# A change to a kernel

A Trainium2 kernel in Tile. Each change is traced through the code before it is run; then its result is given, and at the end why.

## The inputs

The reference program's inputs, by name, type and shape:

~~~text
x: float32 [32, 128, 128]
ctx_1024: float32 [32, 128, 128]
L0_attn_qn_w: float32 [128]
L0_attn_qn_b: float32 [128]
L0_attn_q_w: float32 [128, 128]
L0_attn_q_b: float32 [128]
L0_attn_kvn_w: float32 [128]
L0_attn_kvn_b: float32 [128]
L0_attn_kv_w: float32 [128, 256]
L0_attn_kv_b: float32 [256]
L0_attn_out_w: float32 [128, 128]
L0_attn_out_b: float32 [128]
L0_attn_ln_w: float32 [8]
L0_attn_ln_b: float32 [8]
L0_attn_rh_w: float32 [128, 1]
L0_attn_rh_b: float32 [1]
L0_xattn_w_kv: float32 [128, 2048]
L0_xattn_w_q: float32 [128, 1024]
L0_xattn_w_out1: float32 [1024, 128]
L0_xattn_w_out2: float32 [128, 128]
L0_xattn_gamma: float32 [128]
L0_ffn_router_weight: float32 [16, 128]
L0_ffn_e_bias: float32 [16]
L0_ffn_gate_w: float32 [16, 64, 128]
L0_ffn_up_w: float32 [16, 64, 128]
L0_ffn_down_w: float32 [16, 128, 64]
L0_ffn_sh_gate_w: float32 [128, 128]
L0_ffn_sh_up_w: float32 [128, 128]
L0_ffn_sh_down_w: float32 [128, 128]
L1_attn_w_qkv: float32 [384, 128]
L1_attn_w_out: float32 [128, 128]
L1_attn_sorf_signs: float32 [16, 4, 3, 64]
L1_attn_sorf_scales: float32 [16, 4, 64]
L1_xattn_w_q: float32 [128, 128]
L1_xattn_b_q: float32 [128]
L1_xattn_w_k: float32 [128, 128]
L1_xattn_b_k: float32 [128]
L1_xattn_w_v: float32 [128, 128]
L1_xattn_b_v: float32 [128]
L1_xattn_w_o: float32 [128, 128]
L1_xattn_b_o: float32 [128]
L1_ffn_gate_w: float32 [16, 128]
L1_ffn_expert_bias: float32 [16]
L1_ffn_w1: float32 [16, 128, 128]
L1_ffn_w2: float32 [16, 128, 128]
L1_ffn_w3: float32 [16, 128, 128]
L1_ffn_sw1: float32 [128, 128]
L1_ffn_sw2: float32 [128, 128]
L1_ffn_sw3: float32 [128, 128]
~~~

## The kernel

This version passes the check below. Parts that the changes do not touch are left out, as marked.

~~~python
from contextlib import ExitStack, contextmanager
import numpy as np
import concourse.bass as bass
import concourse.tile as tile
from concourse import mybir
from concourse._compat import with_exitstack
F32 = mybir.dt.float32
I32 = mybir.dt.int32
AF = mybir.ActivationFunctionType
ALU = mybir.AluOpType
AX = mybir.AxisListType
B, S, D = 32, 128, 128
T = B * S
GB = 4
GT = GB * S
NG = T // GT
NH, HD = 16, 8
XC, XD = 8, 64
E = 16
BIG = 1e30
def _constants():
# ... lines 22 to 47 left out
    pair, part = (p % HD) // 2, p % 2
# ... lines 49 to 57 left out
def _swap(w):
    return w.reshape(*w.shape[:-1], -1, 2)[..., ::-1].reshape(w.shape)
def _layout(i):
    col = lambda v: np.asarray(v).reshape(128, 1)
    rows = lambda v, n: np.broadcast_to(np.asarray(v).reshape(1, -1), (128, n))
    chunks = lambda w: w.reshape(-1, 128, w.shape[-1]).transpose(1, 0, 2).reshape(128, -1)
    i = {k: np.asarray(v) for k, v in i.items()}
    kvw, kvb = i["L0_attn_kv_w"], i["L0_attn_kv_b"]
    xkv = i["L0_xattn_w_kv"]
# ... lines 67 to 72 stand in the diff
            "qn_w": col(i["L0_attn_qn_w"]),
            "qn_b": col(i["L0_attn_qn_b"]),
            "kvn_w": col(i["L0_attn_kvn_w"]),
# ... lines 76 to 107 left out
            "tiles": rows(128 * np.arange(8, dtype=np.float32), 8),
# ... lines 109 to 130 left out
        "w0f": {
            "r": i["L0_ffn_router_weight"].T,
            "g": i["L0_ffn_gate_w"].reshape(1024, 128).T,
            "u": i["L0_ffn_up_w"].reshape(1024, 128).T,
            "d": chunks(i["L0_ffn_down_w"].transpose(0, 2, 1).reshape(1024, 128)),
# ... lines 136 to 141 stand in the diff
        "w1f": {
            "r": i["L1_ffn_gate_w"].T,
            "gud": np.stack(
# ... lines 145 to 156 left out
def _spans(pieces):
    out, at = {}, 0
# ... lines 159 to 163 left out
    def __init__(self, tile_, spans):
        self.tile, self.spans = tile_, spans
# ... lines 166 to 172 left out
def general_decoder(ctx: ExitStack, tc: tile.TileContext, ins, spans, out: bass.AP):
    nc = tc.nc
    res = ctx.enter_context(tc.tile_pool(name="res", bufs=1))
    st = ctx.enter_context(tc.tile_pool(name="st", bufs=4))
    psum = ctx.enter_context(tc.tile_pool(name="psum", bufs=1, space=bass.MemoryType.PSUM))
    def sm(shape, name):
        return psum.tile(shape, F32, name=name, tag="sm", bufs=3)
    def sc(shape, name):
        return psum.tile(shape, F32, name=name, tag="sc", bufs=5)
    mm = nc.tensor.matmul
    def load(name, eng, tag=None):
        n = ins[name].shape[1]
        t = res.tile([128, n], F32, name="in_" + name, tag=tag or name)
        eng.dma_start(out=t, in_=ins[name])
        return _Pieces(t, spans[name])
    x = [res.tile([128, GT], F32, name=f"x{g}") for g in range(NG)]
    cx = [res.tile([128, GT], F32, name=f"ctx{g}") for g in range(NG)]
# ... lines 190 to 192 left out
    K = load("const", nc.sync)
# ... lines 194 to 196 left out
    W0X = load("w0x", nc.sync, "wide")
    load_groups(cx, ins["ctx"], nc.sync)
    W0F = load("w0f", nc.sync)
    W1A = load("w1a", nc.sync)
    W1X = load("w1x", nc.sync)
    ident = K["ident"]
    ones = res.tile([128, 128], F32, name="ones")
# ... lines 204 to 209 left out
        tiles = [res.tile(shape, F32, name=f"{name}{k}") for k in range(n)]
        for t in tiles:
            fill(t)
        turn = [0]
# ... lines 214 to 229 left out
        for _ in range(3):
# ... lines 231 to 240 left out
        mm(pc, lhsT=K["center"], rhs=src, start=True, stop=True)
# ... lines 242 to 255 left out
        _, ve = variance(sq, GB, 1e-5)
# ... lines 257 to 262 left out
    def rep(ap, n, at):
        ap = ap.unsqueeze(at)
        shape = list(ap.shape)
        shape[at] = n
        return ap.to_broadcast(shape)
    def values8(src, w, b):
        pv = sm([128, NH, HD], "pval")
        mm(pv, lhsT=src[:, bass.ts(b, S)], rhs=w, start=True, stop=True)
# ... lines 271 to 275 left out
        mm(po, lhsT=w, rhs=aT, start=True, stop=True)
# ... lines 277 to 289 left out
    def grouped(head, per=GB):
        made = {}
        def get(u):
            for h in (u // per, (u + 1) // per):
                if h not in made and h < NG * GB // per:
                    made[h] = head(h)
            return made[u // per]
        return get
    def attention8(wk, head, w_v, bv, scale, finish):
        made, aTs = grouped(head), {}
# ... lines 300 to 347 left out
        wk = phase("l0a")
# ... lines 349 to 450 left out
        wk = phase("l0x")
# ... lines 452 to 485 left out
        made, aTs = grouped(head, HB), {}
        halves = [slice(64 * r, 64 * r + 64) for r in range(2)]
# ... lines 488 to 589 left out
    NBR = 8
    def pick(v, n, k, desc):
        m = v.shape[1]
        eq = st.tile([128, m, n], F32, name=f"eq{n}", bufs=2)
        top = st.tile([128, m], F32, name=f"top{n}", bufs=2)
        for _ in range(k):
            nc.vector.tensor_reduce(top, v, AX.X, ALU.max)
            nc.vector.tensor_tensor(eq, v, rep(top, n, 2), ALU.is_equal)
            nc.vector.tensor_tensor(eq, eq, rep(desc, m, 1), ALU.mult)
            nc.vector.tensor_reduce(top, eq, AX.X, ALU.max)
            nc.vector.tensor_tensor(eq, eq, rep(top, n, 2), ALU.is_equal)
            nc.vector.scalar_tensor_tensor(v, eq, -BIG, v, ALU.mult, ALU.add)
    def picked(v):
        nc.vector.tensor_scalar(v, v, -0.1 * BIG, None, ALU.is_lt)
# ... lines 604 to 609 left out
        pairs = wk.tile([128, NBR * 4, 6], F32, name="pairs", bufs=2)
        for d, at in ((1, 0), (2, 3), (3, 5)):
            w = 4 - d
            nc.vector.tensor_tensor(pairs[:, :, at : at + w], v4[:, :, 0:w], v4[:, :, d:4], ALU.add)
        gs = wk.tile([128, NBR, 4], F32, name="gs", bufs=2)
# ... lines 615 to 621 left out
        den = st.tile([128, NBR], F32, name="den")
# ... lines 623 to 625 left out
        comb = wk.tile([128, NBR, E], F32, name="comb", bufs=2)
# ... lines 627 to 637 left out
        top = st.tile([128, NBR], F32, name="rtop")
# ... lines 639 to 641 left out
        den = st.tile([128, NBR], F32, name="den")
        nc.vector.tensor_reduce(den, v, AX.X, ALU.add)
        nc.vector.reciprocal(den, den)
        comb = wk.tile([128, NBR, E], F32, name="comb", bufs=2)
# ... lines 646 to 648 left out
        wk = phase(tag)
        nch = E // per
# ... lines 651 to 653 left out
        hs = [wk.tile([128, GT], F32, name=f"hx{g}", bufs=1) for g in range(NG)]
# ... lines 655 to 689 left out
                sg = wk.tile([128, GT], F32, name="sg", bufs=3)
# ... lines 691 to 708 left out
        wk = phase("l1a")
# ... lines 710 to 714 left out
        mm(p1, lhsT=had, rhs=w1, start=True, stop=True)
# ... lines 716 to 718 left out
        mm(p2, lhsT=had[:, 0:NF], rhs=w2, start=True, stop=True)
# ... lines 720 to 786 left out
        wk = phase("l1x")
# ... lines 788 to 807 left out
    def phase(name):
        return phases[-1].enter_context(tc.tile_pool(name=name, bufs=2, reuse_waits="tile"))
# ... lines 810 to 824 left out
def fast_decoder(ctx: ExitStack, tc: tile.TileContext, ins, spans, out: bass.AP):
    nc = tc.nc
    res = ctx.enter_context(tc.tile_pool(name="res", bufs=1))
    st = ctx.enter_context(tc.tile_pool(name="st", bufs=4))
    edge = ctx.enter_context(tc.tile_pool(name="edge", bufs=1, reuse_waits="tile"))
# ... lines 830 to 834 left out
    sm, sc, sums, quad = (of_psum(tag) for tag in ("sm", "sc", "sums", "quad"))
    last = [None]
    def mm(*args, **kw):
        last[0] = nc.tensor.matmul(*args, **kw)
# ... lines 839 to 845 left out
    def load(name, eng, pool=None):
        n = ins[name].shape[1]
        t = (pool or res).tile([128, n], F32, name="in_" + name, bufs=1)
        eng.dma_start(out=t, in_=ins[name])
        return _Pieces(t, spans[name])
    x = [res.tile([128, GB, D], F32, name=f"x{g}") for g in range(NG)]
    cx = [res.tile([128, GT], F32, name=f"ctx{g}") for g in range(NG)]
# ... lines 853 to 857 left out
    K = load("few", nc.sync)
    F = load("fast", nc.sync, res0)
    ident = K["ident"]
    WIDE = ins["w0x"].shape[1] + ins["w0f"].shape[1]
    def load_wide(eng, *names):
        t = res.tile([128, WIDE], F32, name="wide")
        at, out = 0, []
# ... lines 865 to 872 left out
    (W0X, load_w0x), (W0F, load_w0f), _ = load_wide(nc.sync, "w0x", "w0f")
# ... lines 874 to 894 left out
    halves = {}
    for e in (-0.5, 0.5):
        halves[e] = res.tile([128, 1], F32, name=f"half{len(halves)}")
# ... lines 898 to 907 left out
        tiles = [pool.tile(shape, F32, name=f"{name}{k}", bufs=1) for k in range(n)]
        for t in tiles:
            fill(t)
        turn = [0]
# ... lines 912 to 930 left out
        for _ in range(3):
# ... lines 932 to 948 left out
        parts = st.tile([128, n, 6], F32, name=f"parts{n}")
# ... lines 950 to 955 left out
    def normed(wk, g, mv, r, n=None, second=nc.gpsimd):
        if n is None:
            n = wk.tile([128, GB, D], F32, name="xn", bufs=2)
# ... lines 959 to 965 left out
        pt = sm([128, GB, S], "pxn")
        for b in range(GB):
            nc.tensor.transpose(pt[:, b, :], n[:, b, :], ident)
        pt = pt.rearrange("p b s -> p (b s)")
# ... lines 970 to 987 left out
    def rep(ap, n, at):
        ap = ap.unsqueeze(at)
        shape = list(ap.shape)
        shape[at] = n
        return ap.to_broadcast(shape)
# ... lines 993 to 1008 left out
    def pieces(stage, k):
        made = stage(k)
        if made is not None:
            yield from made
    def steps(*stages, between=(), as_written=None, others=()):
# ... lines 1014 to 1023 left out
        def one(s):
# ... lines 1025 to 1040 left out
            for several in now:
                several = list(several)
# ... lines 1043 to 1056 left out
        for s in range(end if as_written is None else as_written):
            one(s)
        if as_written is not None:
            engines = {getattr(mybir.EngineType, name) for name in ("PE", "DVE", "Activation", "Pool", *others)}
            with tc.manual_schedule(engines=engines):
# ... lines 1062 to 1067 stand in the diff
        AT_BUFS = 2 if checked else 1
        spread = with_ones(wk, 3)
        def weights(u):
            g, b = divmod(u, GB)
            tok = bass.ts(b, S)
            v, qb, k = made[g]
# ... lines 1074 to 1080 left out
            for n in range(2):
                e.append(wk.tile([128, 8, S], F32, name="e", bufs=E_BUFS))
# ... lines 1083 to 1113 left out
        mm(p, lhsT=bv.to_broadcast([128, 128]), rhs=w, start=True, stop=True)
# ... lines 1115 to 1121 left out
        NQ = 3 * D + 1
        spare = wk.tile([128, 8, S], F32, name="e", bufs=E_BUFS).rearrange("p h s -> p (h s)")
        spare = spare[:, 0 : D + 2 * NQ]
# ... lines 1125 to 1127 left out
        raw = fused["w"]
# ... lines 1129 to 1133 left out
        mm(pw, lhsT=fused["center"], rhs=wf, start=True, stop=False)
# ... lines 1135 to 1148 left out
        mm(pm, lhsT=halves[0.5].to_broadcast([128, 128]), rhs=most, start=True, stop=True)
# ... lines 1150 to 1152 left out
        factors, xn, hs, backs, ys, sqs, made = {}, {}, {}, {}, {}, {}, {}
# ... lines 1154 to 1241 left out
        stages = norms, scaled, biased, turn_in, project, head_means, head_squares, head_norms, turn
        return *stages, *attention8(wk, scale, made, F["o0"], False)
    def l0_xattn(wk):
        scale = float(XD**-0.5)
        HB = 2
        HT = HB * S
        halves = [slice(64 * r, 64 * r + 64) for r in range(2)]
        dram = ctx.enter_context(tc.tile_pool(name="l0xd", bufs=3, space=bass.MemoryType.DRAM))
        factors, xn, hs, made, es, vs, avs, recs, shares, o1s, outs = ({} for _ in range(11))
# ... lines 1251 to 1257 left out
        def project(name, w, some=range(0, XC, 2), early=False):
# ... lines 1259 to 1383 left out
    def first_layers(after):
        wk = phase("l0", attention_psum)
        norms, scaled, biased, turn_in, project, head_means, head_squares, head_norms, turn, *stages = l0_attn(wk, load_others)
        weights, average, finish = stages
# ... lines 1388 to 1391 left out
        first = lambda stage: lambda g: stage(wk, g)
# ... lines 1393 to 1401 left out
        steps(
# ... lines 1403 to 1431 left out
            between=[
# ... lines 1433 to 1445 left out
                (lambda _: choose(0, 5), 30, 1, 11),
                (filled, 17, 1, NT // 4),
            ],
# ... lines 1449 to 1473 stand in the diff
        pl = sm([128, 2 * S], "logits")
        for c, rows in enumerate(quarters):
            mm(pl[rows], lhsT=r, rhs=sources[c // 2][:, bass.ts(c % 2, 2 * S)], start=True, stop=True)
        t = wk.tile([128, GT], F32, name=name, bufs=2)[:, 0 : 2 * S]
        nc.scalar.copy(t, pl)
        pt = sm([128, 2, S], "plogits")
# ... lines 1480 to 1486 stand in the diff
        v = wk.tile([128, NBR, E], F32, name="v", bufs=1)
        nc.vector.tensor_tensor(v, s, rep(P["e_bias"], NBR, 1), ALU.add)
        yield
        v4 = v.rearrange("p b (q e) -> p (b q) e", e=4)
        pairs = wk.tile([128, NBR * 4, 6], F32, name="pairs", bufs=1)
        for d, at in ((1, 0), (2, 3), (3, 5)):
            w = 4 - d
            nc.vector.tensor_tensor(pairs[:, :, at : at + w], v4[:, :, 0:w], v4[:, :, d:4], ALU.add)
            yield
# ... lines 1496 to 1508 stand in the diff
        den = st.tile([128, NBR], F32, name="den")
        nc.vector.tensor_reduce(den, v, AX.X, ALU.add)
        yield
        nc.vector.tensor_scalar(den, den, 1e-20, None, ALU.add)
        yield
        nc.vector.reciprocal(den, den)
        yield
        comb = wk.tile([128, NBR, E], F32, name="comb", bufs=1)
# ... lines 1517 to 1519 left out
    def greatest(v):
        t = st.tile([128, NBR, E], F32, name=f"eq{E}", bufs=2)
        best, same = t[:, :, 0:8], t[:, :, 8:12]
        for b in range(NBR):
            nc.vector.max(best[:, b], v[:, b])
            if b % 2:
                yield
        nc.vector.tensor_tensor(same, best[:, :, 0:4], best[:, :, 1:5], ALU.is_equal)
        some = off[:, 0 : 4 * NBR].rearrange("p (b k) -> p b k", k=4)
        nc.vector.tensor_tensor(some, some, same, ALU.add)
        yield
        return best
    def route_softmax(lg, wk):
# ... lines 1533 to 1538 left out
        best = yield from greatest(v)
# ... lines 1540 to 1545 left out
        top = st.tile([128, NBR], F32, name="rtop")
# ... lines 1547 to 1552 left out
        den = st.tile([128, NBR], F32, name="den")
        nc.vector.tensor_reduce(den, v, AX.X, ALU.add)
        yield
        nc.vector.reciprocal(den, den)
        yield
        comb = wk.tile([128, NBR, E], F32, name="comb", bufs=1)
# ... lines 1559 to 1565 stand in the diff
        groups = lambda n: range(n * NBR // GB, (n + 1) * NBR // GB)
        xn, hs, combs, choices, weights, shares = {}, {}, {}, {}, {}, {}
        def norm(wk, g):
            xn[g] = yield from norm_factors(g)
# ... lines 1570 to 1576 stand in the diff
            lg = logits(wk, W.wider("r", 32), [hs[g] for g in groups(n)], "xn")
            choices[n] = route(lg, n)
# ... lines 1579 to 1588 stand in the diff
            if n not in combs:
                choose(n)
            comb = combs.pop(n)
            pt = sm([128, S], "pct")
            nc.tensor.transpose(pt, comb.rearrange("p b e -> p (b e)"), ident)
            cT = wk.tile([128, GT], F32, name="xn", bufs=2)[:, 0:S]
            nc.scalar.copy(cT, pt)
            for i, g in enumerate(groups(n)):
                weights[g] = dram.tile([E, GT], F32, name="combined")
                dst = bass.AP(weights[g].tensor, weights[g].offset, [[S, GB], [GT, E], [1, S]])
                nc.sync.dma_start(out=dst, in_=cT[bass.ts(i, GB * E), :])
        def fetch(wk, g):
            cd = weights.pop(g)
            shares[g] = []
            for c in range(0, nch, NS):
                t = wk.tile([128, NS, GT], F32, name="share", bufs=16 // NS)
                shares[g].append(t)
                rows = 128 // per
# ... lines 1607 to 1702 stand in the diff
            self.pool_of_owners = wk
        def two_wide(self):
            return (t.rearrange("p (k b e) -> p k b e", k=4, e=E) for t in self.wide())
# ... lines 1706 to 1716 stand in the diff
            yield
            v = edge.tile([128, NBR, E], F32, name="v", bufs=1)
            nc.vector.tensor_tensor(v, s, rep(P["expert_bias"], NBR, 1), ALU.add)
            yield
            best = yield from greatest(v)
            ones, t = self.two_wide()
            self.ones[n] = ones, t
# ... lines 1724 to 1726 left out
            mask = self.masks[n] = by_rows.tile([128, NBR + 1, E], F32, name="mask", bufs=1)
# ... lines 1728 to 1730 left out
            raw = self.parts[n] = by_rows.tile([128, 4, NBR], F32, name="parts", bufs=len(SETS))
# ... lines 1732 to 1736 left out
            top = st.tile([128, NBR], F32, name="rtop")
# ... lines 1738 to 1742 left out
            den = st.tile([128, NBR], F32, name="den")
            nc.vector.tensor_reduce(den, by_batch, AX.X, ALU.add)
            nc.vector.reciprocal(den, den)
            yield
            nc.vector.tensor_tensor(raw, raw, rep(den, 4, 1), ALU.mult)
        def placed(self, n):
            mask, (ones, picked) = self.masks.pop(n), self.ones.pop(n)
            pp = sm([128, NBR + 1, E], "places")
# ... lines 1751 to 1757 stand in the diff
            tiles = by_rows.tile([128, E], F32, name="expert_tiles", bufs=1)
            small = self.square()
            t = small[:, :, 0:8]
            nc.vector.tensor_tensor(t, rep(pos[:, NBR], 8, 2), rep(self.C["tiles"], E, 1), ALU.is_gt)
            yield
            nc.vector.tensor_reduce(tiles, t, AX.X, ALU.add)
            yield
            ends = by_rows.tile([128, E], F32, name="expert_ends", bufs=1)
            t = small
            nc.vector.tensor_tensor(t, rep(K["desc16"], E, 1), rep(K["desc16"], E, 2), ALU.is_ge)
# ... lines 1768 to 1782 left out
            slots = by_rows.tile([128, 4, NBR], F32, name="slots", bufs=1)
# ... lines 1784 to 1797 left out
            of = self.of[n] = by_rows.tile([128, 1], F32, name="of", bufs=1)
            nc.vector.tensor_reduce(of, ends, AX.X, ALU.add)
            nc.vector.tensor_scalar(of, of, E - 1.0, None, ALU.min)
        def owned(self, n):
            pt = sm([1, S], "powner")
            nc.tensor.transpose(pt, self.of.pop(n), ident)
            self.owners[n] = self.pool_of_owners.tile([1, S], I32, name=f"owner{n}", bufs=1)
            nc.vector.tensor_copy(self.owners[n], pt)
        def way_out(self, n, some):
# ... lines 1807 to 1819 stand in the diff
        wk = phase(tag, mixture_psum)
        tables.later(wk)
        made = stages[-1]
        hs, choices, shares, NS = made["hs"], made["choices"], {}, made["NS"]
        xn, places, parts, owners = tables.xn, tables.places, tables.parts, tables.owners
        factors, held, ys, sgs, outs = ({} for _ in range(5))
        of_set = lambda n: range(n * NBR // GB, (n + 1) * NBR // GB)
        def norm(g):
            factors[g] = yield from norm_factors_by_vector(g)
        def scaled(g):
            xn[g] = wk.tile([128, GB, D], F32, name="xr", bufs=2)
            yield from normed(wk, g, *factors.pop(g), xn[g], nc.vector)
        def turn(g):
            hs[g] = wk.tile([128, GT], F32, name="hx", bufs=2)
# ... lines 1834 to 1840 left out
        def routing(n):
            lg = logits(wk, W.wider("r", 32), [hs[g] for g in of_set(n)], "turned")
            choices[n] = tables.route(lg, n)
            next(choices[n])
        def chosen(n):
            yield from choices.pop(n)
# ... lines 1847 to 1855 left out
            xq = wk.tile([128, 4, D], F32, name="rows", bufs=3)
# ... lines 1857 to 1861 left out
                w = wk.tile([128, 3, S], F32, name="row_weights", bufs=12)
# ... lines 1863 to 1869 left out
        def rows_turned(n, q):
            xq, ws = held[n, q]
            pt = sm([128, 4, S], "prows")
            for j in range(4):
                nc.tensor.transpose(pt[:, j], xq[:, j], ident)
            h = wk.tile([128, 4, S], F32, name="hrows", bufs=2)
            nc.scalar.copy(h, pt)
            e = owner(n, 4 * q + 3, mybir.EngineType.Activation)
            here = W["gud"].rearrange("p (e f) -> p e f", e=E)[:, bass.ds(e, 1), :]
            nc.scalar.copy(ws[3].rearrange("p k f -> p (k f)"), here.rearrange("p e f -> p (e f)"))
            held[n, q] = h, ws
        def rows_up(n, q):
            h, ws = held[n, q]
            pg, pu = sc([128, 4, S], "pg"), sc([128, 4, S], "pu")
            for i, p in enumerate((pg, pu)):
                for j, w in enumerate(ws):
                    mm(p[:, j], lhsT=w[:, i], rhs=h[:, j], start=True, stop=True)
            sg = wk.tile([128, 4, S], F32, name="sgrows", bufs=2)
            nc.scalar.activation(sg, pg, AF.Silu)
            nc.vector.tensor_tensor(sg, sg, pu, ALU.mult)
            held[n, q] = sg, ws
        def rows_down(n, q):
            sg, ws = held.pop((n, q))
            py = sm([128, 4, D], "pyrows")
            for j, w in enumerate(ws):
                mm(py[:, j], lhsT=sg[:, j], rhs=w[:, 2], start=True, stop=True)
            y = wk.tile([128, 4, D], F32, name="yrows", bufs=2)
            nc.scalar.copy(y, py)
            nc.scalar.dma_start(out=four_tiles(rows_out[n], q), in_=y)
        def way_back(n, u):
            outs[n, u] = wk.tile([128, 4, D], F32, name="back", bufs=3)
            for k in range(4):
                nc.gpsimd.indirect_dma_start(
                    out=outs[n, u][:, k],
                    out_offset=None,
                    in_=rows_out[n],
                    in_offset=bass.IndirectOffsetOnAxis(ap=places[n][:, k, u : u + 1], axis=0),
                )
        def added(n, u):
            xb = x[n * NBR // GB + u // GB][:, u % GB, :]
            t = outs.pop((n, u))
            for k in range(4):
                nc.vector.scalar_tensor_tensor(xb, t[:, k], parts[n][:, k, u : u + 1], xb, ALU.mult, ALU.add)
# ... lines 1913 to 1919 left out
            sg = sgs[g, c] = wk.tile([128, GT], F32, name="sg", bufs=4)
# ... lines 1921 to 1936 left out
        dense = [(g, c) for g in range(NG) if g * GB // NBR not in SETS for c in range(E + 1)]
# ... lines 1938 to 1945 left out
        END = NQ + Q + 1
# ... lines 1947 to 1955 left out
        waiting = []
        def ups(s):
            for item in at.get(s, ()):
                chunk_up(*item)
                waiting.append(item)
                yield
                if len(at[s]) > 1 and len(waiting) > 2:
                    chunk_down(*waiting.pop(0))
                    yield
        def downs(s):
            while len(waiting) > (2 if s < Q or END <= s < LAST - 3 else 0):
                chunk_down(*waiting.pop(0))
                yield
        def each(stage, keys):
            return lambda k: stage(*keys[k])
        def several(stage, keys):
            def run(_):
                for k in keys:
                    yield from pieces(stage, k)
            return run
# ... lines 1976 to 2240 left out
    mixture_psum = {"sm": 2, "sc": 4, "sums": 2}
    attention_psum = {"sm": 4, "quad": 1}
    E_BUFS = 6
    def phase(name, banks=plain_psum):
        kinds.clear()
        kinds.update(banks)
        space = bass.MemoryType.PSUM
        psums.append(
            phases[-1].enter_context(tc.tile_pool(name=name + "p", bufs=1, space=space, reuse_waits="tile"))
        )
        return phases[-1].enter_context(tc.tile_pool(name=name, bufs=2, reuse_waits="tile"))
    @contextmanager
    def scope():
        with ExitStack() as stack:
# ... lines 2255 to 2272 stand in the diff
        with scope():
# ... lines 2274 to 2291 stand in the diff
        last_layer("l1f", W1F, mixture1, of_expert, tables)
    bad = nc.values_load(
        flag[0:1, 0:1], min_val=0, max_val=1, skip_runtime_bounds_check_because="a comparison made it"
    )
    return bad
def tile_decoder(tc: tile.TileContext, ins, spans, out: bass.AP):
    bad = fast_decoder(tc, ins, spans, out)
    with tc.If(bad > 0):
        general_decoder(tc, ins, spans, out)
def kernel(**inputs):
    import concourse.bacc as _bacc
    from concourse.bass_utils import run_bass_kernel_spmd as _run
    pieces = {"const": _constants(), **_layout(inputs)}
# ... lines 2305 to 2320 left out
~~~

## The check

Each version is built for the chip and then run in the instruction-level simulator with its race detector on. The run must end, and the outputs must be finite and agree with the reference within bounds. A version can fail by a data race, a semaphore race, a deadlock, NaN or inf, wrong values, a read of memory that it has not written, or a refusal by the build. The simulator fills memory that was never written with NaN and refuses most reads of bytes that still belong to an earlier tile. Tile gives a tile its slot at its first write; tiles of one tag take their slots in the order in which the code first writes them, while other ready work may be reordered; a deadlock over slots is found when the kernel is built. The race detector takes semaphore waits and drains, with what follows from them, as order. Queue order serves between TensorE's matmuls and transposes, except in the row-tile case below; on another engine it does not order a compute instruction's write after an earlier compute instruction's read, whatever the distance. It also counts as data races, when nothing orders them, two engines on one PSUM bank and 32-partition quadrant, reads included; two matmuls from different row tiles of one tiling mode into one bank and quadrant; and two Pool instructions in which different Q7 cores both read or both write the same 16 partitions, the cores being counted from each operand's start partition. A wait on an engine's compute instruction covers its earlier compute instructions. Most reads of SBUF or PSUM bytes last written under another tensor's name are refused, padding included.

## Change 1, to the kernel above

~~~diff
--- before.py
+++ after.py
@@ -67,6 +67,8 @@
     qkv = i["L1_attn_w_qkv"].T
     q1, k1, v1 = qkv[:, :128], qkv[:, 128:256], qkv[:, 256:]
     signs, scales = i["L1_attn_sorf_signs"], i["L1_attn_sorf_scales"]
+    down = i["L0_ffn_down_w"].transpose(2, 0, 1)
+    twice = np.concatenate([down, down], 0)
     pad = lambda a: np.concatenate([a, np.zeros((128 - len(a), a.shape[1]), a.dtype)], 0)
     return {
         "par": {
@@ -136,6 +138,11 @@
             "sg": i["L0_ffn_sh_gate_w"].T,
             "su": i["L0_ffn_sh_up_w"].T,
             "sd": i["L0_ffn_sh_down_w"].T,
+        },
+        "w0e": {
+            "gud": np.concatenate(
+                [i["L0_ffn_gate_w"].transpose(2, 0, 1), i["L0_ffn_up_w"].transpose(2, 0, 1), twice], 2
+            ).reshape(128, -1),
         },
         "w1a": {"qs": _swap(q1), "ks": _swap(k1), "q": q1, "k": k1, "v": v1, "o": i["L1_attn_w_out"].T},
         "w1x": {n: i["L1_xattn_w_" + n].T for n in "qkvo"},
@@ -1062,6 +1069,8 @@
                 for s in range(as_written, end):
                     one(s)
     NU = NG * GB
+    before4 = res.tile([128, 4, 4], F32, name="before4")
+    nc.vector.tensor_tensor(before4, rep(K["desc4"], 4, 1), rep(K["desc4"], 4, 2), ALU.is_gt)
     quarters = [slice(32 * c, 32 * c + 32) for c in range(4)]
     def attention8(wk, scale, made, w, checked=True, sending=NG):
         aTs, recs, es = {}, {}, {}
@@ -1449,25 +1458,6 @@
             as_written=0,
         )
     NBR = 8
-    def pick(v, n, k, desc):
-        m = v.shape[1]
-        eq = st.tile([128, m, n], F32, name=f"eq{n}", bufs=2)
-        top = st.tile([128, m], F32, name=f"top{n}", bufs=2)
-        for _ in range(k):
-            nc.vector.tensor_reduce(top, v, AX.X, ALU.max)
-            yield
-            nc.vector.tensor_tensor(eq, v, rep(top, n, 2), ALU.is_equal)
-            yield
-            nc.vector.tensor_tensor(eq, eq, rep(desc, m, 1), ALU.mult)
-            yield
-            nc.vector.tensor_reduce(top, eq, AX.X, ALU.max)
-            yield
-            nc.vector.tensor_tensor(eq, eq, rep(top, n, 2), ALU.is_equal)
-            yield
-            nc.vector.scalar_tensor_tensor(v, eq, -BIG, v, ALU.mult, ALU.add)
-            yield
-    def picked(v):
-        nc.vector.tensor_scalar(v, v, -0.1 * BIG, None, ALU.is_lt)
     def by_chunk(s):
         return s.rearrange("p (c j) e -> p c j e", j=2)
     def logits(wk, r, sources, name):
@@ -1480,7 +1470,7 @@
         for j in range(2):
             nc.tensor.transpose(pt[:, j], t[:, bass.ts(j, S)], ident)
         return pt.rearrange("p j (c e) -> p c j e", c=4)[:, :, :, 0:E]
-    def route_groups(lg, wk):
+    def pick_groups(lg, wk):
         s = wk.tile([128, NBR, E], F32, name="s", bufs=1)
         nc.scalar.activation(by_chunk(s), lg, AF.Sigmoid)
         yield
@@ -1496,13 +1486,28 @@
         gs = wk.tile([128, NBR, 4], F32, name="gs", bufs=1)
         nc.vector.tensor_reduce(gs.rearrange("p b q -> p (b q)"), pairs, AX.X, ALU.max)
         yield
-        yield from pick(gs, 4, 2, K["desc4"])
-        picked(gs)
+        g_of, g_by = rep(gs, 4, 3), rep(gs, 4, 2)
+        more_ = pairs[:, :, 0:4].rearrange("p (b q) e -> p b q e", q=4)
+        same = st.tile([128, NBR, E], F32, name=f"eq{E}", bufs=2).rearrange("p b (q e) -> p b q e", e=4)
+        nc.vector.tensor_tensor(more_, g_by, g_of, ALU.is_gt)
+        yield
+        nc.vector.tensor_tensor(same, g_by, g_of, ALU.is_equal)
+        yield
+        nc.vector.tensor_tensor(same, same, rep(before4, NBR, 1), ALU.mult)
+        yield
+        nc.vector.tensor_tensor(more_, more_, same, ALU.add)
+        yield
+        nc.vector.tensor_reduce(gs, more_, AX.X, ALU.add)
+        yield
+        nc.vector.tensor_scalar(gs, gs, 1.5, None, ALU.is_lt)
         yield
         nc.vector.tensor_tensor(v4, v4, rep(gs.rearrange("p b q -> p (b q)"), 4, 2), ALU.mult)
         yield
-        yield from pick(v, E, 4, K["desc16"])
-        picked(v)
+        best = yield from greatest(v)
+        return s, v, best
+    def route_groups(lg, wk):
+        s, v, best = yield from pick_groups(lg, wk)
+        nc.vector.tensor_tensor(v, v, rep(best[:, :, 3], E, 2), ALU.is_ge)
         yield
         nc.vector.tensor_tensor(v, v, s, ALU.mult)
         yield
@@ -1559,7 +1564,7 @@
         nc.vector.tensor_tensor(comb, v, rep(den, E, 2), ALU.mult)
         yield
         return comb
-    def mixture(tag, W, route, per, last, weights_of, more={}, kept=lambda g: None):
+    def mixture(tag, W, route, per, more={}, kept=lambda g: None):
         nch = E // per
         NS = 4
         dram = ctx.enter_context(tc.tile_pool(name=tag + "d", bufs=4, space=bass.MemoryType.DRAM))
@@ -1570,7 +1575,7 @@
         def scaled(wk, g):
             xn[g] = yield from normed(wk, g, *xn[g], kept(g))
         def turn(wk, g):
-            pool, bufs = (edge, 2) if g in groups(0) else (wk, 5)
+            pool, bufs = (edge, 2) if g in groups(0) else (wk, 2)
             hs[g] = more[g] if g in more else pool.tile([128, GT], F32, name="hx", bufs=bufs)
             by_feature(xn.pop(g), hs[g])
         def routing(wk, n):
@@ -1579,10 +1584,11 @@
             choose(n, 1)
         def choose(n, some=-1):
             try:
-                while some:
+                while some and n in choices:
                     next(choices[n])
                     some -= 1
             except StopIteration as end:
+                del choices[n]
                 if end.value is not None:
                     combs[n] = end.value
         def send(wk, n):
@@ -1607,96 +1613,226 @@
                 for i in range(per):
                     src = bass.AP(cd.tensor, cd.offset + (c * per + i) * GT, [[0, rows], [per * GT, NS], [1, GT]])
                     nc.sync.dma_start(out=t[bass.ts(i, rows)], in_=src)
-        ys = {}
-        def experts(wk, u):
-            g, half = divmod(u, 2)
-            if half == 0:
+        made = {"hs": hs, "choices": choices, "weights": weights, "shares": shares, "NS": NS}
+        return norm, scaled, turn, routing, choose, send, fetch, made
+    def back_of(tables, rows, n, u, t):
+        for k in range(4):
+            nc.gpsimd.indirect_dma_start(
+                out=t[:, k],
+                out_offset=None,
+                in_=rows[n],
+                in_offset=bass.IndirectOffsetOnAxis(ap=tables.places[n][:, k, u : u + 1], axis=0),
+            )
+    def add_back(tables, n, u, t):
+        xb = x[n * NBR // GB + u // GB][:, u % GB, :]
+        for k in range(4):
+            nc.vector.scalar_tensor_tensor(xb, t[:, k], tables.parts[n][:, k, u : u + 1], xb, ALU.mult, ALU.add)
+    def middle_layer(tag, W, stages, weights_of, tables, more, rooms):
+        wk = phase(tag, mixture_psum)
+        tables.later(wk)
+        made = stages[-1]
+        norm, scaled, turn, routing, _, send, fetch = (lambda k, stage=stage: stage(wk, k) for stage in stages[:7])
+        choose = stages[4]
+        hs, choices, shares, NS = made["hs"], made["choices"], made["shares"], made["NS"]
+        held, ys, sgs, outs = ({} for _ in range(4))
+        nch = E // 2
+        halves = [slice(64 * r, 64 * r + 64) for r in range(2)]
+        also = [lambda k, stage=stage: stage(wk, k) for stage in more]
+        of_set = lambda n: range(n * NBR // GB, (n + 1) * NBR // GB)
+        def rows_of(n, q):
+            xq = wk.tile([128, 4, D], F32, name="rows", bufs=3)
+            nc.sync.dma_start(out=xq, in_=four_tiles(rows0_in[n], q))
+            every = ins["w0e"].rearrange("p (e f) -> p e f", e=E)
+            ws = []
+            for t in range(4 * q, 4 * q + 4):
+                e = nc.values_load(
+                    tables.owners[n][0:1, t : t + 1],
+                    (mybir.EngineType.SP,),
+                    min_val=0,
+                    max_val=E - 1,
+                    skip_runtime_bounds_check_because="a count of ends, limited",
+                )
+                w = wk.tile([128, 2, S], F32, name="row_weights", bufs=12)
+                src = every[:, bass.ds(e, 1), :].rearrange("p e f -> p (e f)")
+                nc.sync.dma_start(out=w.rearrange("p k f -> p (k f)"), in_=src)
+                ws.append(w)
+            held[n, q] = xq, ws
+        def rows_turned(n, q):
+            xq, ws = held[n, q]
+            pt = sm([128, 4, S], "prows")
+            for j in range(4):
+                nc.tensor.transpose(pt[:, j], xq[:, j], ident)
+            h = wk.tile([128, 4, S], F32, name="hrows", bufs=2)
+            nc.scalar.copy(h, pt)
+            held[n, q] = h, ws
+        def rows_up(n, q):
+            h, ws = held[n, q]
+            p = sc([128, 2, 2, S], "pgu")
+            for pair in range(2):
+                for i in range(2):
+                    for r, rows in enumerate(halves):
+                        j = 2 * pair + r
+                        mm(p[rows, i, pair], lhsT=ws[j][:, 0, bass.ts(i, 64)], rhs=h[:, j], start=True, stop=True)
+            sg = wk.tile([128, 2, S], F32, name="sgrows", bufs=2)
+            nc.scalar.activation(sg, p[:, 0], AF.Silu)
+            nc.vector.tensor_tensor(sg, sg, p[:, 1], ALU.mult)
+            held[n, q] = sg, ws
+        def rows_down(n, q):
+            sg, ws = held.pop((n, q))
+            py = [sc([128, 2, D], "pyrows") for _ in halves]
+            for pair in range(2):
+                for r, rows in enumerate(halves):
+                    j = 2 * pair + r
+                    mm(py[r][:, pair], lhsT=sg[rows, pair], rhs=ws[j][rows, 1], start=True, stop=True)
+            y = wk.tile([128, 4, D], F32, name="yrows", bufs=2)
+            for r in range(2):
+                nc.scalar.copy(y[:, r::2], py[r])
+            nc.scalar.dma_start(out=four_tiles(rows0_out[n], q), in_=y)
+        def way_back(n, u):
+            outs[n, u] = rooms[u % 2]
+            back_of(tables, rows0_out, n, u, outs[n, u])
+        def added(n, u):
+            add_back(tables, n, u, outs.pop((n, u)))
+        def chunk_up(g, c):
+            if g not in ys:
                 ys[g] = sums([128, GT], "y")
-            y, h = ys[g], hs[g]
-            for c in range(nch // 2) if half == 0 else range(nch // 2, nch + 1):
-                wg, wu, wd = weights_of(c) if c < nch else (W["sg"], W["su"], W["sd"])
-                pg = sc([128, GT], "pg")
-                mm(pg, lhsT=wg, rhs=h, start=True, stop=True)
-                pu = sc([128, GT], "pu")
-                mm(pu, lhsT=wu, rhs=h, start=True, stop=True)
-                sg = wk.tile([128, GT], F32, name="sg", bufs=4)
-                nc.scalar.activation(sg, pg, AF.Silu)
-                nc.vector.tensor_tensor(sg, sg, pu, ALU.mult)
-                if c < nch:
-                    nc.vector.tensor_tensor(sg, sg, shares[g][c // NS][:, c % NS], ALU.mult)
-                mm(y, lhsT=wd, rhs=sg, start=(c == 0), stop=(c == nch and not last))
-            if half == 0:
-                return
-            t = wk.tile([128, GT], F32, name="y", bufs=2)
-            if last:
-                for b in range(GB):
-                    mm(y[:, bass.ts(b, S)], lhsT=x[g][:, b, :], rhs=ident, start=False, stop=(b == GB - 1))
-                nc.scalar.copy(t, y)
-                nc.scalar.dma_start(out=out[:, bass.ts(g, GT)], in_=t)
-                return
-            nc.scalar.copy(t, y)
+            wg, wu, _ = weights_of(c) if c < nch else (W["sg"], W["su"], None)
+            pg, pu = sc([128, GT], "pg"), sc([128, GT], "pu")
+            for p, w in ((pg, wg), (pu, wu)):
+                mm(p, lhsT=w, rhs=hs[g], start=True, stop=True)
+            sg = sgs[g, c] = wk.tile([128, GT], F32, name="sg", bufs=4)
+            nc.scalar.activation(sg, pg, AF.Silu)
+            nc.vector.tensor_tensor(sg, sg, pu, ALU.mult)
+            if c < nch:
+                nc.vector.tensor_tensor(sg, sg, shares[g][c // NS][:, c % NS], ALU.mult)
+        def chunk_down(g, c):
+            wd = W["sd"] if c == nch else tuple(weights_of(c))[2]
+            first = c == 0 or g * GB // NBR in SETS0
+            mm(ys[g], lhsT=wd, rhs=sgs.pop((g, c)), start=first, stop=(c == nch))
+            if c == nch:
+                done.append(g)
+        def turned_back(g):
+            t = wk.tile([128, GT], F32, name="y", bufs=1)
+            nc.scalar.copy(t, ys.pop(g))
             pt = sm([128, GB, D], "pyt")
             for b in range(GB):
                 nc.tensor.transpose(pt[:, b, :], t[:, bass.ts(b, S)], ident)
             nc.vector.tensor_tensor(x[g], x[g], pt, ALU.add)
-        made = {"hs": hs, "choices": choices, "weights": weights, "NS": NS}
-        return norm, scaled, turn, routing, choose, send, fetch, experts, made
-    def mixture_layer(tag, stages, more=()):
-        wk = phase(tag, mixture_psum)
-        norm, scaled, turn, routing, _, send, fetch, experts = (
-            lambda k, stage=stage: stage(wk, k) for stage in stages[:8]
-        )
-        R = NBR // GB
-        NR = NG // R
-        also = [lambda k, stage=stage: stage(wk, k) for stage in more]
-        def groups(*several):
-            def run(n):
-                for g in range(n * R, (n + 1) * R):
-                    for stage in several:
-                        yield from pieces(stage, g)
+        dense = [(g, c) for g in range(NG) if g * GB // NBR not in SETS0 for c in range(nch + 1)]
+        alone = [(g, nch) for g in range(NG) if g * GB // NBR in SETS0]
+        quads = [(n, q) for n in SETS0 for q in range(QUADS)]
+        NQ = len(quads)
+        Q = 13
+        at, todo = {}, dense + alone
+        s = 0
+        while todo:
+            at[s] = [todo.pop(0) for _ in range(min(len(todo), 1 if Q <= s < Q + NQ else 2))]
+            s += 1
+        LAST = max(s + 1, Q + NQ + 1)
+        waiting, done = [], []
+        def ups(s):
+            for item in at.get(s, ()):
+                chunk_up(*item)
+                waiting.append(item)
+                yield
+                if len(waiting) > 2:
+                    chunk_down(*waiting.pop(0))
+                    yield
+        def downs(s):
+            while len(waiting) > (2 if s < LAST - 2 else 0):
+                chunk_down(*waiting.pop(0))
+                yield
+        def ends(s):
+            while done:
+                turned_back(done.pop(0))
+                yield
+        def each(stage, keys):
+            return lambda k: stage(*keys[k])
+        def several(stage, keys):
+            def run(_):
+                for k in keys:
+                    yield from pieces(stage, k)
             return run
+        def chosen(n, some):
+            while some and n in choices:
+                choose(n, 1)
+                some -= 1
+                yield
+        n1, n2, n3 = 1, 2, 3
+        once = lambda stage, k, s: (lambda _: stage(k), s, 1, 1)
+        to_send = lambda n: [(n, [(u, k) for k in range(4)]) for u in range(NBR)]
+        batches = lambda n: [(n, u) for u in range(NBR)]
+        norm_, scaled_, turn_ = ({n: several(stage, of_set(n)) for n in (1, 2, 3)} for stage in (norm, scaled, turn))
+        routing_ = {n: (lambda _, n=n: routing(n)) for n in (1, 2, 3)}
+        some_of = lambda n, some: (lambda k: chosen(n, some[k]))
         steps(
-            (lambda _: groups(norm, scaled)(1), 0, 1, 1),
-            (lambda n: groups(norm, scaled)(n + 2), 2, 4, NR - 2),
-            (also[0], 10, 1, 1),
-            (fetch, 0, 1, 1),
-            (lambda _: groups(turn)(1), 0, 1, 1),
-            (also[5], 18, 1, 1),
-            (also[4], 14, 1, 1),
-            (lambda n: groups(turn)(n + 2), 2, 4, NR - 2),
-            (lambda n: fetch(2 * n + 3), 4, 4, NR - 1),
-            (lambda n: routing(n + 1), 0, 4, NR - 1),
-            (lambda _: fetch(1), 2, 1, 1),
-            (lambda n: send(n + 1), 3, 4, NR - 1),
-            (lambda n: stages[4](n + 1), 0, 4, NR - 1),
-            (experts, 0, 1, 2 * NG),
-            (lambda n: fetch(2 * n + 2), 3, 4, NR - 1),
-            (also[1], 10, 1, 1),
-            (also[3], 13, 1, 1),
-            (also[2], 11, 1, 1),
+            once(fetch, 0, 0),
+            once(fetch, 1, 2),
+            once(fetch, 4, 7),
+            once(fetch, 5, 9),
+            once(fetch, 6, 13),
+            once(fetch, 7, 18),
+            (turn_[n1], 0, 1, 1, norm_[n1], scaled_[n1]),
+            (turn_[n2], 4, 1, 1, norm_[n2], scaled_[n2]),
+            (turn_[n3], 2, 1, 1, norm_[n3], scaled_[n3]),
+            (routing_[n1], 0, 1, 1),
+            (routing_[n2], 6, 1, 1),
+            (routing_[n3], 3, 1, 1),
+            once(send, n2, 6),
+            once(send, n3, 9),
+            once(tables.owned, n1, 4),
+            (each(rows_turned, quads), Q, 1, NQ),
+            (ups, 0, 1, LAST),
+            (each(rows_down, quads), Q + 1, 1, NQ),
+            (downs, 0, 1, LAST),
+            (each(rows_up, quads), Q, 1, NQ),
+            (ends, 0, 1, LAST + 1),
+            (also[0], 14, 1, 1),
+            (also[5], 22, 1, 1),
+            (also[4], 18, 1, 1),
+            (also[3], 17, 1, 1),
+            (also[1], 14, 1, 1),
+            (also[2], 15, 1, 1),
+            between=[
+                (norm_[n1], 0, 1, 1),
+                (scaled_[n1], 0, 1, 1),
+                (some_of(n1, (14, 14, -1)), 0, 1, 3, routing_[n1]),
+                once(tables.placed, n1, 3),
+                (each(tables.way_out, to_send(n1)), 3, 1, NBR),
+                (norm_[n2], 2, 1, 1),
+                (scaled_[n2], 3, 1, 1),
+                (norm_[n3], 1, 1, 1),
+                (scaled_[n3], 2, 1, 1),
+                (some_of(n2, (10, 10, -1)), 6, 1, 3, routing_[n2]),
+                (some_of(n3, (10, 10, -1)), 3, 1, 3, routing_[n3]),
+                (each(rows_of, quads), Q - 1, 1, NQ),
+                (each(way_back, batches(n1)), Q + QUADS + 2, 1, NBR),
+                (each(added, batches(n1)), Q + QUADS + 3, 1, NBR),
+            ],
+            as_written=0,
+            others=("SP",),
         )
     SETS = (0, 2, 3)
     NT = 4 * NBR + E
     QUADS = NT // 4 - 1
     in_dram = ctx.enter_context(tc.tile_pool(name="tables", bufs=1, space=bass.MemoryType.DRAM))
+    SETS0 = (1,)
     rows_in, rows_out = (
         {n: in_dram.tile([NT * S, D], F32, name=f"{name}{n}") for n in SETS} for name in ("rows_in", "rows_out")
+    )
+    rows0_in, rows0_out = (
+        {n: in_dram.tile([NT * S, D], F32, name=f"{name}{n}") for n in SETS0} for name in ("rows0_in", "rows0_out")
     )
     def four_tiles(t, q):
         return t[bass.ts(q, 4 * S), :].rearrange("(p t) f -> p t f", t=4)
     def filled(q):
-        for n in SETS:
-            nc.sync.dma_start(out=four_tiles((rows_in if q < QUADS else rows_out)[n], q), in_=rep(ident, 4, 1))
+        for t in (rows0_in if q < QUADS else rows0_out, rows_in if q < QUADS else rows_out):
+            for n in t:
+                nc.sync.dma_start(out=four_tiles(t[n], q), in_=rep(ident, 4, 1))
     class Tables:
-        def __init__(self, spare, C):
-            self.C = C
+        def __init__(self, C, homes, rows, wide, thin, pool):
+            self.C, self.homes, self.rows, self.wide, self.thin, self.pool_of_owners = C, homes, rows, wide, thin, pool
             self.xn, self.ones, self.masks, self.parts, self.places, self.of, self.owners = ({} for _ in range(7))
-            self.one = by_rows.tile([128, 1], F32, name="one")
-            nc.vector.memset(self.one, 1.0)
-            self.spare = spare[:, 0 : NBR * D].rearrange("p (g b f) -> p g b f", b=GB, f=D)
-            self.wide = lambda: [cx[i] for i in (2, 3)]
-            self.thin = lambda: cx[4][:, 0 : E * E]
-            self.pool_of_owners = by_rows
         def later(self, wk):
             self.wide = lambda: [wk.tile([128, 4 * NBR * E], F32, name=f"wide{i}", bufs=1) for i in range(2)]
             self.thin = lambda: wk.tile([128, E * E], F32, name="thin", bufs=1)
@@ -1706,11 +1842,31 @@
         def square(self):
             return self.thin().rearrange("p (a b) -> p a b", b=E)
         def kept(self, g):
-            if g < 2:
-                self.xn[g] = self.spare[:, g]
-            elif g * GB // NBR in SETS:
-                self.xn[g] = cx[g - 2].rearrange("p (b f) -> p b f", f=D)
+            if g in self.homes:
+                self.xn[g] = self.homes[g]
             return self.xn.get(g)
+        def route_groups(self, lg, n, wk):
+            ones, t = self.two_wide()
+            self.ones[n] = ones, t
+            s, v, best = yield from pick_groups(lg, wk)
+            for k in range(4):
+                nc.vector.tensor_tensor(ones[:, k], v, rep(best[:, :, k], E, 2), ALU.is_equal)
+                yield
+            mask = self.masks[n] = by_rows.tile([128, NBR + 1, E], F32, name="mask", bufs=1)
+            nc.vector.memset(mask[:, NBR], 0.0)
+            nc.vector.tensor_tensor(mask[:, 0:NBR], v, rep(best[:, :, 3], E, 2), ALU.is_ge)
+            yield
+            raw = self.parts[n] = by_rows.tile([128, 4, NBR], F32, name="parts", bufs=len(SETS))
+            nc.vector.tensor_tensor(t, ones, rep(s, 4, 1), ALU.mult)
+            yield
+            nc.vector.tensor_reduce(raw, t, AX.X, ALU.add)
+            yield
+            den = st.tile([128, NBR], F32, name="den")
+            nc.vector.tensor_reduce(den, raw.rearrange("p k b -> p b k"), AX.X, ALU.add)
+            nc.vector.tensor_scalar(den, den, 1e-20, None, ALU.add)
+            nc.vector.reciprocal(den, den)
+            yield
+            nc.vector.scalar_tensor_tensor(raw, raw, 2.5, rep(den, 4, 1), ALU.mult, ALU.mult)
         def route(self, lg, n):
             s = edge.tile([128, NBR, E], F32, name="s", bufs=1)
             nc.vector.tensor_copy(by_chunk(s), lg)
@@ -1751,7 +1907,7 @@
             mm(pp, lhsT=self.C["below"], rhs=mask, start=True, stop=False)
             for b in range(NBR):
                 rhs = rep(mask[:, b], NBR - b, 1)
-                mm(pp[:, b + 1 :], lhsT=self.one.to_broadcast([128, 128]), rhs=rhs, start=False, stop=(b == NBR - 1))
+                mm(pp[:, b + 1 :], lhsT=one.to_broadcast([128, 128]), rhs=rhs, start=False, stop=(b == NBR - 1))
             pos = by_rows.tile([128, NBR + 1, E], F32, name="pos", bufs=1)
             nc.vector.tensor_copy(pos, pp)
             yield
@@ -1807,13 +1963,14 @@
             for u, k in some:
                 b, g = u % GB, n * NBR // GB + u // GB
                 sent = nc.gpsimd.indirect_dma_start(
-                    out=rows_in[n],
+                    out=self.rows[n],
                     out_offset=bass.IndirectOffsetOnAxis(ap=self.places[n][:, k, u : u + 1], axis=0),
                     in_=self.xn[g][:, b],
                     in_offset=None,
                 )
-                tc.declare_no_dep(sent.ins, group=f"rows{n}", reason="rows of different places")
-                tc.add_to_no_dep_group(f"rows{n}", sent.ins)
+                of_rows = f"{self.rows[n].tensor.name}"
+                tc.declare_no_dep(sent.ins, group=of_rows, reason="rows of different places")
+                tc.add_to_no_dep_group(of_rows, sent.ins)
                 nc.gpsimd.nop()
                 yield
     def last_layer(tag, W, stages, of_expert, tables):
@@ -2255,18 +2412,24 @@
             phases.append(stack)
             yield stack
     flag = res.tile([1, 1], I32, name="flag")
+    homes0 = {g: W0X.tile[:, bass.ts(g - 2, GT)].rearrange("p (b f) -> p b f", b=GB) for g in range(2, 6)}
+    tables0 = Tables(None, homes0, rows0_in, None, None, None)
     mixture0 = mixture(
         "l0f",
         W0F,
-        lambda lg, _: route_groups(lg, edge),
+        lambda lg, n: tables0.route_groups(lg, n, edge) if n in SETS0 else route_groups(lg, edge),
         2,
-        False,
-        lambda c: (W0F[k][:, bass.ts(c, 128)] for k in "gud"),
+        {g: W0X.tile[:, bass.ts(g + 2, GT)] for g in range(2, 6)},
+        tables0.kept,
     )
     with scope():
         first_layers(mixture0)
     first_only.close()
     by_rows = ctx.enter_context(tc.tile_pool(name="by_rows", bufs=1, reuse_waits="tile"))
+    C = load("last", nc.sync, by_rows)
+    one = by_rows.tile([128, 1], F32, name="one")
+    nc.vector.memset(one, 1.0)
+    tables0.C = C
     with tc.tile_pool(name="l1early", bufs=1, reuse_waits="tile") as early:
         late = []
         W1A, W1X, L = (load(name, nc.sync, early) for name in ("w1a", "w1x", "later"))
@@ -2274,18 +2437,24 @@
             stages = []
             def l1_setup(_, k):
                 stages.extend(l1_attn(early, late))
-            mixture_layer(
+            middle_layer(
                 "l0f",
+                W0F,
                 mixture0,
+                lambda c: (W0F[k][:, bass.ts(c, 128)] for k in "gud"),
+                tables0,
                 (l1_setup, *(lambda _, k, i=i: stages[i](k) for i in range(5))),
+                (homes0[2], homes0[3]),
             )
         (W1F, load_w1f), spare = load_wide(nc.sync, "w1f")
         load_w1f()
-        C = load("last", nc.sync, by_rows)
-        tables = Tables(spare, C)
+        spare = spare[:, 0 : NBR * D].rearrange("p (g b f) -> p g b f", b=GB, f=D)
+        homes = {0: spare[:, 0], 1: spare[:, 1]}
+        homes.update((g, cx[g - 2].rearrange("p (b f) -> p b f", f=D)) for g in range(4, NG))
+        tables = Tables(C, homes, rows_in, lambda: [cx[2], cx[3]], lambda: cx[4][:, 0 : E * E], by_rows)
         of_expert = lambda c: (W1F["gud"][:, bass.ts(3 * c + i, 128)] for i in range(3))
         route = lambda lg, n: tables.route(lg, n) if n in SETS else route_softmax(lg, edge)
-        mixture1 = mixture("l1f", W1F, route, 1, True, of_expert, {2: cx[0], 3: cx[1], 4: cx[4], 5: cx[5]}, tables.kept)
+        mixture1 = mixture("l1f", W1F, route, 1, {2: cx[0], 3: cx[1], 4: cx[4], 5: cx[5]}, tables.kept)
         with scope():
             second_layers(stages, early, late, mixture1, tables)
     with scope():
~~~

### Trace

1. Hunks in order.
- `_layout`: adds `down`, `twice` and the input `w0e` ("gud").
- `before4`: a [128,4,4] `res` tile written by VectorE.
- `pick`/`picked` are removed from `fast_decoder`; `pick_groups` ranks groups in `pairs` and an `eq16` tile, then calls `greatest`.
- `mixture`: loses `last`/`weights_of`; `hx` bufs 5 to 2; `choose` deletes finished generators; `experts` is gone.
- `middle_layer` replaces `mixture_layer`: rows path for set 1, dense path for sets 0, 2, 3, new tags `rows`, `row_weights`, `hrows`, `sgrows`, `yrows`, PSUM tiles `pgu`/`pyrows` from `sc`, and a new `steps` table.
- `SETS0`, `rows0_in`, `rows0_out`, `filled` over both.
- `Tables`: homes, rows, `route_groups`; `one` and `C` loaded earlier; no-dep group named by tensor.
- Bottom: `homes0` and hs in `W0X.tile`, `rooms` from `homes0[2]`, `homes0[3]`.

2. Weights. `L0_ffn_down_w` is [16,128,64], as the old "d" piece shows; transposed (2,0,1) it is [64,16,128], doubled to [128,16,128]. Gate and up give [128,16,64] each. Concatenated: [128,16,256], so 4096 columns. `row_weights` is [128,2,S], 256 columns per expert. `ws[j][:, 0, bass.ts(i, 64)]` takes gate for i=0, up for i=1; `ws[j][rows, 1]` takes the down half that lies on the same partitions as `sg[rows, pair]`. Shapes match.

3. Group ranking. Are ties ranked as the old code ranked them? `g_by` is gs[e], `g_of` is gs[q]; `before4[q,e]` is desc[e] > desc[q], so an equal earlier group counts. Every row counts groups ahead; `< 1.5` keeps ranks 0 and 1. All patterns have three free dims. `more_` overwrites `pairs` only after the max reduce has read it. Closed.

4. Expert pick. `greatest` returns eight maxima; `best[:, :, 3]` is the fourth; ties among the first five add into `off`. How `off` reaches `flag` is left out; `greatest` already feeds it for `route_softmax`.

5. PSUM row tiling. `rows_up` writes `p[rows, i, pair]` with K=128, M=64: column tiles at partitions 0 and 64 of one bank, each a complete group with start=True, so a cleared bit harms no open sum. `rows_down` has K=64 at partitions 0 and 64, two row tiles. The Trainium skill says two row tiles may not write one bank and quadrant together. `py = [sc([128, 2, D], "pyrows") for _ in halves]` gives each its own bank. Closed by that line.

6. Homes in `W0X.tile`. Columns 0..2047 hold xn of groups 2..5; `bass.ts(g + 2, GT)` holds hs of them, 2048..4095. Is w0x that wide? The later `spare[:, 0 : NBR * D]` needs 1024 columns past w1f (at least 16+6144), so the wide tile is broad; the full w1f and w0x widths stand partly in left-out lines and are not settled. `rooms` reuse `homes0[2]`, `homes0[3]` from step Q+QUADS+2 = 26, after `way_out` at 3..10 read them. Room u%2 is refilled two steps later, after `added(u)`. No clash.

7. Space in `l0f`: about 33 KiB of new tiles against 8 KiB saved, with `C` loaded earlier. The total cannot be formed.

8. The step table. Tuples are stage, first step, stride, count. Set 1: routing at 0, choosing at 0..2, `placed` at 3, `owned` at 4, rows from 12. It leaves no `comb`. Sets 2 and 3:
- `(routing_[n3], 3, 1, 1)`, `some_of(n3, (10, 10, -1))` at 3, 4, 5, `once(send, n3, 9)`.
- `(routing_[n2], 6, 1, 1)`, `some_of(n2, (10, 10, -1))` at 6, 7, 8, `once(send, n2, 6)`.
With `n1, n2, n3 = 1, 2, 3`, set 3 is routed before set 2, yet set 2 is sent before set 3.

9. Does the single `comb` slot survive that? `route_groups(lg, edge)` makes `comb = wk.tile([128, NBR, E], F32, name="comb", bufs=1)` in `edge`. By step 5 set 3's generator has run to its end: roughly 24 yields against 1+10+10 and then all the rest. Its comb is written on VectorE and held in `combs[3]`. Its only reader is `nc.tensor.transpose(pt, comb..., ident)` in `send(3)`, at step 9.

10. Step 6: `routing(2)` starts the generator; `send(2)` finds `n not in combs`, so `choose(n)` runs it to the end inside step 6. That writes set 2's comb, a second tile of the same tag with one slot, then a TensorE transpose of it. The VectorE write needs set 3's comb released, hence the TensorE transpose of step 9. TensorE reaches that only after the step 6 transpose of set 2's comb, which waits for this very VectorE write.

11. Could the step 9 transpose move ahead? The call has `as_written=0`, and `with tc.manual_schedule(engines=engines)` names PE and DVE, so both keep the written order from step 0. A different order inside step 6 does not help: set 2's transpose stays in step 6, three steps before set 3's. Could set 0's comb matter? It is sent before this layer's sets 2 and 3, so it plays no part. The cycle stands: VectorE comb(2) to TensorE transpose(3) to TensorE transpose(2) to VectorE comb(2).

12. Remaining places. `s`, `v`, `pairs`, `gs` with one buffer are safe, as set 3 is through with them by step 5 and set 2 starts at 6. `fetch(4)` at 7 follows `send(2)` at 6, and `fetch(6)` at 13 follows `send(3)` at 9, so the dictionary lookups succeed. `chosen` tolerates a finished generator through `n in choices`. `eq16` with two buffers is used set after set.

13. Weighing: the comb cycle holds on every schedule that keeps TensorE and VectorE as written, and slot cycles are met when the kernel is built, before any value is simulated. Space and the left-out widths are only possible faults. The forecast is a deadlock over the one `comb` slot in `edge`.

Verdict before the run: it deadlocks (chance of passing: 12 in 100).

### Result

The version deadlocked.

~~~text
DeadlockException: Deadlock detected!
Tile wide_7977 (needed by I-7978, InstDMACopy from kernel.py::877) is waiting for a slot of tag 'wide' (without tag= or offset=, a tile's tag is its name) of pool 'res' (bufs=1); all of that tag's slots are held by wide_90.
Tile comb_6600 (needed by I-6601, InstTensorScalarPtr from kernel.py::1522) is waiting for a slot of tag 'comb' (without tag= or offset=, a tile's tag is its name) of pool 'edge' (bufs=1); all of that tag's slots are held by comb_6549.
If the tiles on a line above must be live at the same time, raise bufs= for their tag or give some of them another tag.
  line 2486, in kernel: with tile.TileContext(nc) as tc:
~~~

## Trying a fix

Steps 9 to 11 found this: comb_6600 is set 2's `comb`, comb_6549 set 3's, in `edge` with bufs=1. wide_7977 likely waits behind it. Sending set 3 at step 5 frees the slot before set 2 writes, without the memory that bufs=2 would cost.

~~~diff
--- before.py
+++ after.py
@@ -1780,5 +1780,5 @@
             (routing_[n3], 3, 1, 1),
             once(send, n2, 6),
-            once(send, n3, 9),
+            once(send, n3, 5),
             once(tables.owned, n1, 4),
             (each(rows_turned, quads), Q, 1, NQ),
~~~

Set 3's transpose now stands at step 5, before set 2's routing at 6, so the one `comb` slot is free in written order. `send` finishes the generator itself, and `chosen` tolerates that. Groups 4 and 5 use `homes0`, so `xn` slots stay free. No memory is added; faults hidden behind the deadlock, such as other slots, races or values, remain the main risk. Chance of passing: 66 in 100.

The patched version deadlocked.

~~~text
DeadlockException: Deadlock detected!
Tile wide_7977 (needed by I-7978, InstDMACopy from kernel.py::877) is waiting for a slot of tag 'wide' (without tag= or offset=, a tile's tag is its name) of pool 'res' (bufs=1); all of that tag's slots are held by wide_90.
Tile share_7236 (needed by I-7237, InstDMACopy from kernel.py::1615) is waiting for a slot of tag 'share' (without tag= or offset=, a tile's tag is its name) of pool 'l0f' (bufs=4); all of that tag's slots are held by share_6724, share_6862, share_6865, share_7233.
If the tiles on a line above must be live at the same time, raise bufs= for their tag or give some of them another tag.
  line 2486, in kernel: with tile.TileContext(nc) as tc:
~~~

### A second try, on top of the first

The first fault is gone: the message names no `comb`, and shows a second fault that it hid. `share` has four slots, two per group. share_6862 and share_6865 are likely group 6's, share_6724 the second of group 5, share_7233 and share_7236 group 7's. `at` takes two chunks a step before Q = 13 and one until 24, nine chunks per group, so group 5 runs from step 14 and its chunk 7, the last reader of its second share, is multiplied at 21. `once(fetch, 7, 18)` asks for that slot at 18. SP keeps written order, so the `rows_of` loads after it wait; the TensorE work on those rows stands before the chunk that frees the slot. wide_7977 likely only follows. The fetch must come after 21 and before group 7's chunk 0 at 28.

~~~diff
--- before.py
+++ after.py
@@ -1772,5 +1772,5 @@
             once(fetch, 5, 9),
             once(fetch, 6, 13),
-            once(fetch, 7, 18),
+            once(fetch, 7, 22),
             (turn_[n1], 0, 1, 1, norm_[n1], scaled_[n1]),
             (turn_[n2], 4, 1, 1, norm_[n2], scaled_[n2]),
~~~

At step 22 both shares of group 5 have been read, and group 7 first needs its own at 28. The other fetches hold: 4 at 7 follows group 0's last use at 3, 5 at 9 follows step 8, 6 at 13 follows step 12. `row_weights` has at most twelve tiles live in written order, and twelve slots. No memory is added. A fault still hidden, such as space, a race over `rooms` or wrong values, could remain, but the cycle shown is closed. Chance of passing: 77 in 100.

The patched version passed the check.

The run confirms that the two moves together suffice, though not on a chip; the first try's run shows the `comb` wait gone. Both moves cure. "The fetch must come after 21 and before group 7's chunk 0 at 28" is too strict: step 28 itself could serve, since `once(fetch, 0, 0)` shares step 0 with group 0's chunk 0. By the printed table step 21 could serve too, since the rows that SP loads at 21, behind the fetch, are first turned at 22, after the chunk that frees the slot. Neither was run.

## Why change 1 failed

Both faults rest on one rule, in the code and the messages: a slot is free only after its tile's last reader, and `as_written=0` holds PE, DVE and, by `others=("SP",)`, SP to the written order. A wait for a later reader closes a cycle if that reader stands behind work that needs the waiter. Before the change, `mixture_layer` routed and sent the sets in one order, four steps apart.

On a chip. The build stops while the instructions are being ordered, so no program exists and nothing reaches a chip.

The trace in hindsight. Steps 8 to 11 decided the first fault. Their recounts hold; of the "roughly 24 yields", 23 are printed before the `comb` line.

Step 3 has a harmless false sentence: "All patterns have three free dims". `gs` is [128, NBR, 4] and `v4` is `"p (b q) e"`, two free dims each.

Step 9's "written on VectorE" rested on left-out lines after `comb`. Step 11's claim on set 0 gave no line; `once(fetch, 0, 0)`, which pops `weights`, supports it.

Step 12 is where the second fault was missed: it checked the fetches for their dictionary lookups, not for the four slots of `share`, and passed over the fetch of group 7 at 18. The `wide` line was not foreseen; it went away with the two cycles.

The patched version changes neither the widths in `W0X.tile` nor the space in `l0f`, so its pass settles the doubts of steps 6 and 7.

To carry over. When a step table on engines held to written order routes work through a tag with few slots, list for each tile the step that first writes it and the step of its last reader, prefetched loads included. A slot's last reader may stand after the next write into it only where nothing that the reader waits for, its own engine's earlier work included, waits for that write. The queues that carry the loads count as engines too.
